# A change to a kernel

A Trainium2 kernel in Tile for eight cores. Each change is traced through the code before it is run; then its result is given, and at the end why.

## The kernel

This version passes the check below.

~~~python
from contextlib import ExitStack
import concourse.bass as bass
from concourse import mybir
from concourse.masks import make_identity
from concourse.replica_groups import CoreAddress, get_dma_mask_from_physical, logical_to_physical_core_id
BF = mybir.dt.bfloat16
F32 = mybir.dt.float32
U32 = mybir.dt.uint32
I32 = mybir.dt.int32
ALU = mybir.AluOpType
ACT = mybir.ActivationFunctionType
AX = mybir.AxisListType
ENG = mybir.EngineType
GROUPS = [list(range(8))]
ROUND = 12582912.0
NT = 4
START = ((0, 4, 6), (0, 4, 6), (0, 0, 6), (0, 0, 5))
NS = (9, 9, 8, 8)
OFF = (0, NS[0], NS[0] + NS[1], NS[0] + NS[1] + NS[2])
NSUM = sum(NS)
PARTS = ((0, 16), (16, 24), (24, 32))
AW = 130
KVW = 512 + 8 * 65
def input_shard_spec():
    return {}
def kernel(tc, ins, outs):
    nc = tc.nc
    x, adj, out = ins["x"], ins["adj"], outs[0]
    W0, a_dst = ins["L0_gnn_W"], ins["L0_gnn_a_dst"]
    Wk, Wq, Wv, Wo = (ins["L1_gnn_" + n] for n in ("Wks", "Wqs", "Wvs", "Wo"))
    pid = nc.sync.partition_id()
    adjTd = [nc.dram_tensor(f"adjTd{t}", [4097, AW], BF) for t in range(NT)]
    kvd = nc.dram_tensor("kvd", [4097, KVW], BF)
    outd = nc.dram_tensor("outd", [NT - 1, 8, 128, 512], BF)
    outl = nc.dram_tensor("outl", [2, 8, 128, 256], BF)
    nc.scalar.preload_act_table_set("natural_log_exp_and_others")
    with tc.sbuf_pool(name="keep", bufs=1) as kp, tc.sbuf_pool(name="work", bufs=2) as wp, \
            tc.psum_pool(name="ps", bufs=2) as pp, tc.manual_schedule(engines={ENG.SP, ENG.Pool}), ExitStack() as ctx:
        xt = kp.tile([128, NT, 512], BF, name="xt")
        nc.sync.dma_start(out=xt[:], in_=x[:].rearrange("(k t c) f -> c k t f", t=NT, c=8)[bass.ds(pid, 1)])
        ab = kp.tile([128, 8, 64], BF, name="ab")
        nc.scalar.dma_start(out=ab[:], in_=a_dst[:].rearrange('h d -> (h d)').unsqueeze(0).to_broadcast([128, 512]))
        w0 = kp.tile([128, 8, 4, 64], BF, name="w0")
        nc.sync.dma_start(out=w0[:], in_=W0[:].rearrange("h (p k) d -> p h k d", k=4))
        zrow = kp.tile([1, KVW], BF, name="zrow")
        nc.vector.memset(zrow[:], 0.0)
        nc.sync.dma_start(out=kvd[0:1, :], in_=zrow[:])
        for t in range(NT):
            nc.scalar.dma_start(out=adjTd[t][0:1, :], in_=zrow[:, 0:AW])
        ident = kp.tile([128, AW], BF, name="ident")
        nc.vector.memset(ident[:, 128:AW], 1.0)
        make_identity(nc, ident[:, 0:128])
        idn = ident[:, 0:128]
        eps = kp.tile([128, 1], F32, name="eps")
        nc.vector.memset(eps[:], 1e-5)
        early = tc.sbuf_pool(name="early", bufs=1)
        ep = early.__enter__()
        adjn = ep.tile([128, NT, 4096], BF, name="adjn")
        av = adj[:].rearrange("(k t c) j -> c k t j", t=NT, c=8)
        for t in range(NT):
            nc.sync.dma_start(out=adjn[:, t, :], in_=av[bass.ds(pid, 1), :, t, :])
        G = kp.tile([128, NT, 520], BF, name="G")
        Gall = [kp.tile([128, 8, 520], BF, name=f"Gall{t}") for t in range(NT)]
        KV = kp.tile([128, NT, KVW], BF, name="KV")
        adjT = kp.tile([128, NT, 32, AW], BF, name="adjT")
        x1 = kp.tile([128, NT, 512], F32, name="x1")
        QT = kp.tile([128, 4, 512], BF, name="QT")
        masks = kp.tile([128, NSUM, AW], BF, name="masks")
        idx_m = kp.tile([128, NSUM], I32, name="idx_m")
        idx_kv = kp.tile([128, NSUM], I32, name="idx_kv")
        tri = ep.tile([128, 128], BF, name="tri")
        nc.gpsimd.memset(tri[:], 1.0)
        nc.gpsimd.affine_select(out=tri[:], in_=tri[:], pattern=[[1, 128]], compare_op=ALU.is_gt, fill=0.0, base=0, channel_multiplier=-1)
        slots = ep.tile([128, max(NS)], BF, name="slots")
        nc.gpsimd.iota(slots[:], pattern=[[1, max(NS)]], base=0, channel_multiplier=0, allow_small_or_imprecise_dtypes=True)
        iok = ep.tile([128, 1], F32, name="iok")
        nc.gpsimd.iota(iok[:], pattern=[[0, 1]], base=0, channel_multiplier=1, allow_small_or_imprecise_dtypes=True)
        ikt = ep.tile([128, 32], BF, name="ikt")
        nc.gpsimd.iota(ikt[:], pattern=[[1, 32]], base=1, channel_multiplier=0, allow_small_or_imprecise_dtypes=True)
        onesm = ep.tile([128, 128], BF, name="onesm")
        nc.gpsimd.memset(onesm[:], 1.0)
        ioa = ep.tile([128, 128, 32], BF, name="ioa")
        nc.gpsimd.iota(ioa[:], pattern=[[1, 128], [0, 32]], base=0, channel_multiplier=0, allow_small_or_imprecise_dtypes=True)
        onesf = ep.tile([128, 32], F32, name="onesf")
        nc.gpsimd.memset(onesf[:], 1.0)
        nc.gpsimd.memset(KV[:, :, 512:].rearrange("p t (h e) -> p t h e", e=65)[:, :, :, 64:65], 1.0)
        cc_cm = tc.collective(
            replica_groups=GROUPS,
            shared_outs=[g[:] for g in Gall] + [kvd[:], outd[:], outl[:]],
            sems=3 * NT + 1,
        )
        cc = cc_cm.__enter__()
        def ln_stats(srcs):
            n = len(srcs)
            mv = wp.tile([128, n, 2], F32, name="mv")
            for i, s in enumerate(srcs):
                st = wp.tile([128, 6], F32, name="st")
                nc.vector.bn_stats(out=st[:], in_=s)
                nc.vector.bn_aggr(out=mv[:, i, :], in_=st[:])
            rs = wp.tile([128, n, 2], F32, name="rs")
            nc.scalar.activation(rs[:, :, 0], mv[:, :, 1], ACT.Ln, bias=eps[:])
            nc.scalar.activation(rs[:, :, 0], rs[:, :, 0], ACT.Exp, scale=-0.5)
            nc.vector.scalar_tensor_tensor(out=rs[:, :, 1], in0=mv[:, :, 0], scalar=-1.0, in1=rs[:, :, 0], op0=ALU.mult, op1=ALU.mult)
            return rs
        def norm_T(src, rs, hT):
            hn = wp.tile([128, 512], BF, name="hn")
            nc.vector.tensor_scalar(out=hn[:], in0=src, scalar1=rs[:, 0:1], scalar2=rs[:, 1:2], op0=ALU.mult, op1=ALU.add)
            pt = pp.tile([128, 4, 128], BF, name="pt", tag="tr")
            hv = hn[:].rearrange("q (i k) -> q k i", k=4)
            for k in range(4):
                nc.tensor.transpose(pt[:, k, :], hv[:, k, :], idn)
            nc.scalar.activation(hT, pt[:], ACT.Relu)
        rs0 = ln_stats([xt[:, t, :] for t in range(NT)])
        wtmp = wp.tile([128, 8, 4, 64], BF, name="wtmp", bufs=1)
        nc.vector.tensor_tensor(out=wtmp[:], in0=w0[:], in1=ab[:].unsqueeze(2).to_broadcast([128, 8, 4, 64]), op=ALU.mult)
        wa = kp.tile([128, 4, 8], BF, name="wa")
        waf = wp.tile([128, 8, 4], F32, name="waf", bufs=1)
        nc.vector.tensor_reduce(out=waf[:], in_=wtmp[:], op=ALU.add, axis=AX.X)
        nc.vector.tensor_copy(wa[:], waf[:].rearrange("p h k -> p k h"))
        for t in range(NT):
            hT0 = wp.tile([128, 4, 128], BF, name="hT0")
            norm_T(xt[:, t, :], rs0[:, t, :], hT0[:])
            pt8 = pp.tile([128, 1, 8], F32, name="pt8", tag="tr")
            for k in range(4):
                nc.tensor.matmul(pt8[:, 0, 0:8], hT0[:, k, :], wa[:, k, :], start=(k == 0), stop=(k == 3))
            pm = pp.tile([128, 8, 64], F32, name="pm", tag="tr")
            for k in range(4):
                nc.tensor.matmul(pm[:], hT0[:, k, :], w0[:, :, k, :], start=(k == 0), stop=(k == 3))
            nc.scalar.activation(G[:, t, 512:520], pt8[:, 0, 0:8], ACT.Exp)
            nc.vector.tensor_tensor(
                out=G[:, t, 0:512].rearrange("p (h d) -> p h d", h=8), in0=pm[:],
                in1=G[:, t, 512:520].unsqueeze(2).to_broadcast([128, 8, 64]), op=ALU.mult)
            n = cc.remote_dma_broadcast_einops(Gall[t][:], G[:, t, :], remote_sem=cc.sems[t], repeat="R p f -> S p R f")
            cc.wait_inc(cc.sems[t], n, acquire=[Gall[t][:]])
        wk = kp.tile([128, 8, 4, 64], BF, name="wk")
        wqp = kp.tile([128, 4, 8, 64], BF, name="wqp")
        wv = kp.tile([128, 8, 4, 64], BF, name="wv")
        wo = kp.tile([128, 4, 512], BF, name="wo")
        weights = (
            (wk, Wk[:].rearrange("h (p k) d -> p h k d", k=4)), (wv, Wv[:].rearrange("h (p k) d -> p h k d", k=4)),
            (wqp, Wq[:].rearrange("h (p k) d -> p k h d", k=4)), (wo, Wo[:].rearrange("(p two) d o -> (two d) p o", two=2)))
        a4 = adjn[:].rearrange("q t (k kt) -> q t kt k", kt=32)
        EVAC = ("sv", "sv", "ssv", "s")
        lists = [dict() for _ in range(NT)]
        def transpose_adj(t, g0=0, g1=6):
            for g in range(g0, g1):
                k0 = 6 * g
                nk = min(6, 32 - k0)
                spare = t < 2 and g % 3 == 2
                pt = pp.tile([128, 2, 512], F32, name="pta", tag="acc2" if spare else "s", bufs=1 if spare else 2)
                for u in range(nk):
                    nc.tensor.matmul(pt[:, u // 3, (u % 3) * AW:(u % 3 + 1) * AW], a4[:, t, k0 + u, :], ident[:], start=True, stop=True)
                if nk == 6:
                    src = pt[:, :, 0:3 * AW]
                    dst = adjT[:, t, k0:k0 + 6, :].rearrange("p (b u) q -> p b (u q)", b=2)
                else:
                    src = pt[:, 0, 0:nk * AW]
                    dst = adjT[:, t, k0:k0 + nk, :].rearrange("p u q -> p (u q)")
                e = EVAC[t][g % len(EVAC[t])]
                if e == "s":
                    nc.scalar.copy(dst, src)
                else:
                    (nc.vector if e == "v" else nc.gpsimd).tensor_copy(dst, src)
        def store_adj(t):
            nc.sync.dma_start(out=adjTd[t][1:, :].rearrange("(k kt) q -> k kt q", kt=32), in_=adjT[:, t, :, :])
        def load_weight(n):
            nc.sync.dma_start(out=weights[n][0][:], in_=weights[n][1])
        def list_counts(t):
            L = lists[t]
            fl = L["fl"] = ep.tile([128, 32], F32, name="fl", bufs=2)
            nc.vector.tensor_scalar(out=fl[:], in0=adjT[:, t, :, 128], scalar1=1.0, scalar2=None, op0=ALU.min)
            inc = L["inc"] = ep.tile([128, 32], F32, name="inc", bufs=2)
            tot = ep.tile([128, 3], BF, name="tot", bufs=2)
            for u, (a, b) in enumerate(PARTS):
                nc.vector.tensor_tensor_scan(out=inc[:, a:b], data0=onesf[:, a:b], data1=fl[:, a:b], initial=0.0, op0=ALU.mult, op1=ALU.add)
                nc.vector.tensor_copy(tot[:, u:u + 1], inc[:, b - 1:b])
            pb = pp.tile([128, 6], F32, name="pb", tag="tr")
            nc.tensor.matmul(pb[:, 0:3], tri[:], tot[:], start=True, stop=True)
            nc.tensor.matmul(pb[:, 3:6], onesm[:], tot[:], start=True, stop=True)
            base = L["base"] = ep.tile([128, 6], F32, name="base", bufs=2)
            nc.vector.tensor_copy(base[:], pb[:])
            for u in range(2):
                nc.vector.tensor_scalar(out=base[:, 3 + u:4 + u], in0=base[:, 3 + u:4 + u], scalar1=128.0 * START[t][u + 1], scalar2=None, op0=ALU.max)
                nc.vector.tensor_tensor(out=base[:, u + 1:u + 2], in0=base[:, u + 1:u + 2], in1=base[:, 3 + u:4 + u], op=ALU.add)
                nc.vector.tensor_tensor(out=base[:, 4 + u:5 + u], in0=base[:, 4 + u:5 + u], in1=base[:, 3 + u:4 + u], op=ALU.add)
        def list_slots(t):
            L = lists[t]
            fl, inc, base = L["fl"], L["inc"], L["base"]
            pos = ep.tile([128, 32], F32, name="pos", bufs=2)
            for u, (a, b) in enumerate(PARTS):
                nc.vector.scalar_tensor_tensor(out=pos[:, a:b], in0=inc[:, a:b], scalar=base[:, u:u + 1], in1=fl[:, a:b], op0=ALU.add, op1=ALU.mult)
            nc.vector.tensor_scalar(out=pos[:], in0=pos[:], scalar1=-1.0, scalar2=None, op0=ALU.add)
            hi = ep.tile([128, 32], F32, name="hi", bufs=2)
            nc.vector.tensor_scalar(out=hi[:], in0=pos[:], scalar1=-63.75, scalar2=1.0 / 128, op0=ALU.add, op1=ALU.mult)
            nc.vector.tensor_scalar(out=hi[:], in0=hi[:], scalar1=ROUND, scalar2=-ROUND, op0=ALU.add, op1=ALU.add)
            lo = ep.tile([128, 32], BF, name="lo", bufs=2)
            nc.vector.scalar_tensor_tensor(out=lo[:], in0=hi[:], scalar=-128.0, in1=pos[:], op0=ALU.mult, op1=ALU.add)
            hib = ep.tile([128, 32], BF, name="hib", bufs=2)
            nc.vector.tensor_copy(hib[:], hi[:])
            ns = NS[t]
            oneh = ep.tile([128, 32, max(NS)], BF, name="oneh", bufs=2)
            nc.vector.tensor_tensor(out=oneh[:, :, 0:ns], in0=hib[:].unsqueeze(2).to_broadcast([128, 32, ns]),
                                    in1=slots[:, 0:ns].unsqueeze(1).to_broadcast([128, 32, ns]), op=ALU.is_equal)
            rhs = L["rhs"] = ep.tile([128, 32, 2, max(NS)], BF, name="rhs", bufs=2)
            nc.vector.tensor_scalar(out=rhs[:, :, 0, 0:ns], in0=oneh[:, :, 0:ns], scalar1=iok[:], scalar2=None, op0=ALU.mult)
            nc.vector.tensor_tensor(out=rhs[:, :, 1, 0:ns], in0=oneh[:, :, 0:ns], in1=ikt[:].unsqueeze(2).to_broadcast([128, 32, ns]), op=ALU.mult)
            oh = L["oh"] = ep.tile([128, 128, 32], BF, name="oh", bufs=2)
            nc.vector.tensor_tensor(out=oh[:], in0=lo[:].unsqueeze(1).to_broadcast([128, 128, 32]), in1=ioa[:], op=ALU.is_equal)
        def list_keys(t):
            ns, oh, rhs = NS[t], lists[t]["oh"], lists[t]["rhs"]
            pl = pp.tile([128, 2, max(NS)], F32, name="pl", tag="tr")
            for kt in range(32):
                nc.tensor.matmul(pl[:, :, 0:ns], oh[:, :, kt], rhs[:, kt, :, 0:ns], start=(kt == 0), stop=(kt == 31))
            li = ep.tile([128, max(NS)], F32, name="li", bufs=2)
            nc.vector.tensor_copy(li[:, 0:ns], pl[:, 1, 0:ns])
            c = slice(OFF[t], OFF[t] + ns)
            nc.vector.scalar_tensor_tensor(out=idx_m[:, c], in0=pl[:, 0, 0:ns], scalar=32.0, in1=li[:, 0:ns], op0=ALU.mult, op1=ALU.add)
            nc.vector.scalar_tensor_tensor(out=li[:, 0:ns], in0=li[:, 0:ns], scalar=128.0, in1=pl[:, 0, 0:ns], op0=ALU.mult, op1=ALU.add)
            nc.vector.tensor_scalar(out=idx_kv[:, c], in0=li[:, 0:ns], scalar1=-127.0, scalar2=0.0, op0=ALU.add, op1=ALU.max)
        def gather_masks(t):
            for c in range(NS[t]):
                i = OFF[t] + c
                nc.gpsimd.indirect_dma_start(
                    out=masks[:, i, :], out_offset=None, in_=adjTd[t][:],
                    in_offset=bass.IndirectOffsetOnAxis(ap=idx_m[:, i:i + 1].bitcast(U32), axis=0))
        accs, hTs = {}, {}
        def aggregate(t, k0, k1):
            if k0 == 0:
                accs[t] = pp.tile([128, 2, 512], F32, name="acc", tag="s" if t % 2 else "acc2", bufs=2 if t % 2 else 1)
            for kt in range(k0, k1):
                l = adjT[:, t, kt, 0:128]
                g = Gall[kt // 8]
                nc.tensor.matmul(accs[t][:, 0, :], l, g[:, kt % 8, 0:512], start=(kt == 0), stop=(kt == 31))
                nc.tensor.matmul(accs[t][:, 1, 0:8], l, g[:, kt % 8, 512:520], start=(kt == 0), stop=(kt == 31))
        def residual(t):
            acc = accs.pop(t)
            rd = wp.tile([128, 8], F32, name="rd")
            nc.vector.reciprocal(rd[:], acc[:, 1, 0:8])
            x1t = x1[:, t, :]
            nc.vector.tensor_tensor(out=x1t.rearrange("p (h d) -> p h d", h=8), in0=acc[:, 0, :].rearrange("p (h d) -> p h d", h=8),
                                    in1=rd[:].unsqueeze(2).to_broadcast([128, 8, 64]), op=ALU.mult)
            nc.vector.tensor_tensor(out=x1t, in0=x1t, in1=xt[:, t, :], op=ALU.add)
            return ln_stats([x1t])
        def normed(t, rs):
            hTs[t] = wp.tile([128, 4, 128], BF, name="hT")
            norm_T(x1[:, t, :], rs[:, 0, :], hTs[t][:])
        def project_qkv(t):
            hT = hTs.pop(t)
            pkv = pp.tile([128, 2, 512], F32, name="pkv", tag="s")
            for u, w in enumerate((wk, wv)):
                for k in range(4):
                    nc.tensor.matmul(pkv[:, u, :], hT[:, k, :], w[:, :, k, :], start=(k == 0), stop=(k == 3))
            nc.scalar.copy(KV[:, t, 0:512], pkv[:, 0, :])
            nc.vector.tensor_copy(KV[:, t, 512:].rearrange("p (h e) -> p h e", e=65)[:, :, 0:64], pkv[:, 1, :].rearrange("p (h d) -> p h d", h=8))
            dst = kvd[1 + 1024 * t:1025 + 1024 * t, :].rearrange("(R p) f -> R p f", R=8)
            n = cc.remote_dma_broadcast_einops(dst, KV[:, t, :], remote_sem=cc.sems[NT + t], repeat="R p f -> S R p f")
            cc.wait_inc(cc.sems[NT + t], n, acquire=[dst])
            pq = pp.tile([128, 4, 128], F32, name="pq", tag="tr")
            for p in range(4):
                for k in range(4):
                    nc.tensor.matmul(pq[:, p, :], wqp[:, k, 2 * p:2 * p + 2, :].rearrange("p h d -> p (h d)"), hT[:, k, :], start=(k == 0), stop=(k == 3))
            nc.scalar.copy(QT[:, :, t * 128:(t + 1) * 128], pq[:])
        order = tc.manual_schedule(engines={ENG.PE})
        order.__enter__()
        transpose_adj(0)
        transpose_adj(1)
        store_adj(1)
        store_adj(0)
        list_counts(0)
        list_slots(0)
        transpose_adj(2)
        store_adj(2)
        for n in range(4):
            load_weight(n)
        list_counts(1)
        transpose_adj(3, 0, 2)
        list_slots(1)
        for g in range(2, 6):
            aggregate(0, 2 * g - 4, 2 * g - 2)
            transpose_adj(3, g, g + 1)
        store_adj(3)
        list_keys(0)
        gather_masks(0)
        list_counts(2)
        aggregate(0, 8, 20)
        list_slots(2)
        list_keys(1)
        gather_masks(1)
        list_counts(3)
        aggregate(0, 20, 32)
        rs = residual(0)
        list_slots(3)
        aggregate(1, 0, 6)
        list_keys(2)
        aggregate(1, 6, 15)
        normed(0, rs)
        aggregate(1, 15, 19)
        project_qkv(0)
        gather_masks(2)
        aggregate(1, 19, 24)
        list_keys(3)
        aggregate(1, 24, 32)
        early.__exit__(None, None, None)
        rs = residual(1)
        aggregate(2, 0, 15)
        normed(1, rs)
        aggregate(2, 15, 19)
        project_qkv(1)
        gather_masks(3)
        aggregate(2, 19, 32)
        outv = out[:].rearrange("(k t r) f -> t r k f", t=NT, r=8)
        def send(cc, t, pieces):
            for arm in tc.SwitchCoreId([ENG.Pool, ENG.SP], n=128):
                lead = arm.logical - arm.logical % 8
                phys = [logical_to_physical_core_id(lead + r, arm.node_id_4) for r in range(8)]
                root = CoreAddress.from_physical(phys[0])
                engines = [get_dma_mask_from_physical(p, phys[0]) for p in phys]
                me = arm.logical % 8
                for Y, dst, sem, _ in pieces:
                    cc.remote_dma(dst[me], Y[:], remote_sem=sem, pid=root.pnc, routing_id=root.rid, dma_engine_mask=engines[me])
                if me == 0:
                    for _, dst, sem, o in pieces:
                        cc.wait_inc(sem, sum(m.bit_count() for m in engines), acquire=[dst])
                        nc.sync.dma_start(out=o, in_=dst)
        seq = [(t, c) for t, c0, c1 in ((0, 0, 4), (1, 0, 6), (0, 4, 9), (1, 6, 9), (2, 0, 8), (3, 0, 8)) for c in range(c0, c1)]
        N = len(seq)
        AHEAD = 11
        ap_ = ctx.enter_context(tc.sbuf_pool(name="att", bufs=3))
        gp = ctx.enter_context(tc.sbuf_pool(name="gat", bufs=AHEAD + 5))
        ends = {max(i for i in range(N) if seq[i][0] == t): t for t in range(NT)}
        kvs, kTs, Pms, avs, os_, Ys, ready = {}, {}, {}, {}, {}, {}, {}
        part = [wp.tile([128, 2, 260], F32, name=f"part{t}", bufs=1) for t in range(2)]
        def slot(i):
            return OFF[seq[i][0]] + seq[i][1]
        def gather(i):
            kvs[i] = gp.tile([128, KVW], BF, name="kv")
            nc.gpsimd.indirect_dma_start(
                out=kvs[i][:], out_offset=None, in_=kvd[0:1 + 128 * PARTS[max(u for u in range(3) if seq[i][1] >= START[seq[i][0]][u])][1], :],
                in_offset=bass.IndirectOffsetOnAxis(ap=idx_kv[:, slot(i):slot(i) + 1].bitcast(U32), axis=0))
        def keys(i):
            pt = pp.tile([128, 4, 128], BF, name="ptk", tag="tr")
            for p in range(4):
                nc.tensor.transpose(pt[:, p, :], kvs[i][:, p * 128:(p + 1) * 128], idn)
            kTs[i] = ap_.tile([128, 4, 128], BF, name="kT")
            nc.vector.tensor_copy(kTs[i][:], pt[:])
        def scores(i):
            t = seq[i][0]
            kT = kTs.pop(i)
            s = pp.tile([128, 2, 4, 128], F32, name="s", tag="s")
            for p in range(4):
                for u in range(2):
                    nc.tensor.matmul(s[:, u, p, :], kT[64 * u:64 * u + 64, p, :], QT[64 * u:64 * u + 64, p, t * 128:(t + 1) * 128], start=True, stop=True)
            P = ap_.tile([128, 8, 128], BF, name="P")
            nc.scalar.activation(P[:], s[:].rearrange("k u p q -> k (u p) q"), ACT.Exp, scale=0.125)
            Pms[i] = ap_.tile([128, 2, 4, 128], BF, name="Pm", bufs=5)
            nc.vector.tensor_tensor(out=Pms[i][:].rearrange("k u p q -> k (u p) q"), in0=P[:],
                                    in1=masks[:, slot(i), 0:128].unsqueeze(1).to_broadcast([128, 8, 128]), op=ALU.mult)
        def first(i):
            return i == 0 or (seq[i - 1][0] != seq[i][0])
        def last(i):
            return i == N - 1 or (seq[i + 1][0] != seq[i][0])
        def values(i):
            t = seq[i][0]
            if first(i):
                avs[t] = pp.tile([128, 2, 512], F32, name="av", tag="acc2", bufs=1)
            accv = avs[t][:, :, 0:260].rearrange("p b (h e) -> p b h e", e=65)
            Pm, kv = Pms.pop(i), kvs.pop(i)
            for h in range(8):
                nc.tensor.matmul(accv[:, h // 4, h % 4, :], Pm[:, h % 2, h // 2, :], kv[:, 512 + 65 * h:577 + 65 * h],
                                 start=(first(i) and h % 4 == 0), stop=last(i), skip_group_check=True)
            if last(i) and i not in ends:
                nc.scalar.copy(part[t][:], avs.pop(t)[:, :, 0:260])
        def norm(t):
            acc = avs.pop(t)
            sums = ap_.tile([128, 2, 260], F32, name="sums", bufs=2)
            if t < 2:
                nc.vector.tensor_tensor(out=sums[:], in0=acc[:, :, 0:260], in1=part[t][:], op=ALU.add)
            else:
                nc.scalar.copy(sums[:], acc[:, :, 0:260])
            sv = sums[:].rearrange("p b (h e) -> p (b h) e", e=65)
            rd = wp.tile([128, 8], F32, name="rd1")
            nc.vector.reciprocal(rd[:], sv[:, :, 64])
            os_[t] = ap_.tile([128, 8, 64], BF, name="o", bufs=2)
            nc.vector.tensor_tensor(out=os_[t][:], in0=sv[:, :, 0:64], in1=rd[:].unsqueeze(2).to_broadcast([128, 8, 64]), op=ALU.mult)
        def finish(t):
            acc = avs.pop(t)
            py = pp.tile([128, 2, 512], F32, name="pyl", tag="s")
            oT = ap_.tile([128, 4, 128], BF, name="oT", bufs=2)
            for u in range(2):
                sv = acc[:, u, 0:260].rearrange("p (h e) -> p h e", e=65)
                rd = wp.tile([128, 4], F32, name="rdl")
                nc.vector.reciprocal(rd[:], sv[:, :, 64])
                o = ap_.tile([128, 4, 64], BF, name="ol", bufs=2)
                nc.vector.tensor_tensor(out=o[:], in0=sv[:, :, 0:64], in1=rd[:].unsqueeze(2).to_broadcast([128, 4, 64]), op=ALU.mult)
                pt = pp.tile([128, 2, 128], BF, name="ptl", tag="tr")
                of = o[:].rearrange("q h d -> q (h d)")
                for p in range(2):
                    nc.tensor.transpose(pt[:, p, :], of[:, p * 128:(p + 1) * 128], idn)
                nc.scalar.copy(oT[:, 2 * u:2 * u + 2, :], pt[:])
            for v in range(2):
                for p in range(4):
                    nc.tensor.matmul(py[:, v, 0:256], oT[:, p, :], wo[:, p, 256 * v:256 * v + 256], start=(p == 0), stop=(p == 3))
                Y = ap_.tile([128, 256], BF, name="Yl", bufs=2)
                nc.vector.tensor_tensor(out=Y[:], in0=py[:, v, 0:256], in1=x1[:, t, 256 * v:256 * v + 256], op=ALU.add)
                Ys[t, v] = Y
        def norm_T1(t):
            pt = pp.tile([128, 4, 128], BF, name="pto", tag="tr")
            of = os_[t][:].rearrange("q h d -> q (h d)")
            for p in range(4):
                nc.tensor.transpose(pt[:, p, :], of[:, p * 128:(p + 1) * 128], idn)
            os_[t] = ap_.tile([128, 4, 128], BF, name="oT", bufs=2)
            nc.scalar.copy(os_[t][:], pt[:])
        def project(t):
            oT = os_.pop(t)
            py = pp.tile([128, 512], F32, name="py", tag="tr")
            for p in range(4):
                nc.tensor.matmul(py[:], oT[:, p, :], wo[:, p, :], start=(p == 0), stop=(p == 3))
            Ys[t] = ap_.tile([128, 512], BF, name="Y", bufs=2)
            nc.vector.tensor_tensor(out=Ys[t][:], in0=py[:], in1=x1[:, t, :], op=ALU.add)
        todo, after, state = [], {}, dict(hold=False, g=0, k=0)
        def gathers(n):
            while state["g"] < min(n, N):
                gather(state["g"])
                state["g"] += 1
        def transposed(n):
            while state["k"] < min(n, N):
                keys(state["k"])
                state["k"] += 1
        def step(i):
            transposed(i + 2)
            if i < N:
                scores(i)
                todo.append(i)
            if state["hold"]:
                state["hold"] = False
            else:
                while len(todo) > 2 or (todo and i >= N):
                    j = todo.pop(0)
                    values(j)
                    if j in ends:
                        if j == N - 1:
                            finish(ends[j])
                            send(cc, ends[j], [(Ys.pop((ends[j], v)), outl[v], cc.sems[3 * NT - 1 + v], outv[ends[j]][:, :, 256 * v:256 * v + 256]) for v in range(2)])
                            break
                        norm(ends[j])
                        after[i + 2] = (norm_T1, ends[j])
                        after[i + 4] = (project, ends[j])
                    if last(j):
                        state["hold"] = i < N
                        break
            if i in after:
                stage, t = after.pop(i)
                stage(t)
                if stage is project:
                    ready[t] = i
            for t in list(Ys):
                if i >= ready[t] + (2 if i + AHEAD >= N else 2 + AHEAD):
                    send(cc, t, [(Ys.pop(t), outd[t], cc.sems[2 * NT + t], outv[t])])
        rs = residual(2)
        aggregate(3, 0, 15)
        normed(2, rs)
        aggregate(3, 15, 19)
        gathers(8)
        project_qkv(2)
        aggregate(3, 19, 30)
        transposed(2)
        aggregate(3, 30, 32)
        rs = residual(3)
        for i in range(3):
            step(i)
        gathers(12)
        normed(3, rs)
        project_qkv(3)
        i = 3
        while i < N or todo or after or Ys:
            gathers(i + AHEAD + 1)
            step(i)
            i += 1
        order.__exit__(None, None, None)
        cc_cm.__exit__(None, None, None)
~~~

## The check

Each version is built for the chip and then run in the instruction-level simulator with its race detector on. The run must end, and the outputs must be finite and agree with the reference within bounds. A version can fail by a data race, a semaphore race, a deadlock, NaN or inf, wrong values, a read of memory that it has not written, or a refusal by the build. The simulator fills memory that was never written with NaN and refuses most reads of bytes that still belong to an earlier tile. Tile gives a tile its slot at its first write; tiles of one tag take their slots in the order in which the code first writes them, while other ready work may be reordered; a deadlock over slots is found when the kernel is built.

## Change 1, to the kernel above

~~~diff
--- before.py
+++ after.py
@@ -13,6 +13,7 @@
 ENG = mybir.EngineType
 GROUPS = [list(range(8))]
 ROUND = 12582912.0
+LIMIT = 1e25
 NT = 4
 START = ((0, 4, 6), (0, 4, 6), (0, 0, 6), (0, 0, 5))
 NS = (9, 9, 8, 8)
@@ -32,8 +33,13 @@
     adjTd = [nc.dram_tensor(f"adjTd{t}", [4097, AW], BF) for t in range(NT)]
     kvd = nc.dram_tensor("kvd", [4097, KVW], BF)
     outd = nc.dram_tensor("outd", [NT - 1, 8, 128, 512], BF)
-    outl = nc.dram_tensor("outl", [2, 8, 128, 256], BF)
+    outl = [nc.dram_tensor(f"outl{v}", [8, 128, 256 + 2 * v], BF) for v in range(2)]
     nc.scalar.preload_act_table_set("natural_log_exp_and_others")
+    flag_pool = tc.sbuf_pool(name="flag", bufs=1)
+    fp = flag_pool.__enter__()
+    okall = fp.tile([128, 8, 2], BF, name="okall")
+    nc.gpsimd.memset(okall[:], 1.0)
+    bad = fp.tile([1, 1], I32, name="bad")
     with tc.sbuf_pool(name="keep", bufs=1) as kp, tc.sbuf_pool(name="work", bufs=2) as wp, \
             tc.psum_pool(name="ps", bufs=2) as pp, tc.manual_schedule(engines={ENG.SP, ENG.Pool}), ExitStack() as ctx:
         xt = kp.tile([128, NT, 512], BF, name="xt")
@@ -59,6 +65,11 @@
         av = adj[:].rearrange("(k t c) j -> c k t j", t=NT, c=8)
         for t in range(NT):
             nc.sync.dma_start(out=adjn[:, t, :], in_=av[bass.ds(pid, 1), :, t, :])
+        diag = kp.tile([128, NT], BF, name="diag")
+        a = adj[:]
+        nc.sync.dma_start(out=diag[:], in_=bass.AP(a.tensor, a.offset + pid * 4097, [[32 * 4097, 128], [8 * 4097, NT], [1, 1]]))
+        rden = kp.tile([128, 2, NT, 8], F32, name="rden")
+        okv = kp.tile([128, 3 + NT], F32, name="okv")
         G = kp.tile([128, NT, 520], BF, name="G")
         Gall = [kp.tile([128, 8, 520], BF, name=f"Gall{t}") for t in range(NT)]
         KV = kp.tile([128, NT, KVW], BF, name="KV")
@@ -86,7 +97,7 @@
         nc.gpsimd.memset(KV[:, :, 512:].rearrange("p t (h e) -> p t h e", e=65)[:, :, :, 64:65], 1.0)
         cc_cm = tc.collective(
             replica_groups=GROUPS,
-            shared_outs=[g[:] for g in Gall] + [kvd[:], outd[:], outl[:]],
+            shared_outs=[g[:] for g in Gall] + [kvd[:], outd[:], outl[0][:], outl[1][:]],
             sems=3 * NT + 1,
         )
         cc = cc_cm.__enter__()
@@ -183,6 +194,7 @@
                 nc.vector.tensor_scalar(out=base[:, 3 + u:4 + u], in0=base[:, 3 + u:4 + u], scalar1=128.0 * START[t][u + 1], scalar2=None, op0=ALU.max)
                 nc.vector.tensor_tensor(out=base[:, u + 1:u + 2], in0=base[:, u + 1:u + 2], in1=base[:, 3 + u:4 + u], op=ALU.add)
                 nc.vector.tensor_tensor(out=base[:, 4 + u:5 + u], in0=base[:, 4 + u:5 + u], in1=base[:, 3 + u:4 + u], op=ALU.add)
+            nc.vector.tensor_scalar(out=okv[:, 3 + t:4 + t], in0=base[:, 5:6], scalar1=128.0 * NS[t], scalar2=None, op0=ALU.is_le)
         def list_slots(t):
             L = lists[t]
             fl, inc, base = L["fl"], L["inc"], L["base"]
@@ -234,11 +246,11 @@
                 nc.tensor.matmul(accs[t][:, 1, 0:8], l, g[:, kt % 8, 512:520], start=(kt == 0), stop=(kt == 31))
         def residual(t):
             acc = accs.pop(t)
-            rd = wp.tile([128, 8], F32, name="rd")
-            nc.vector.reciprocal(rd[:], acc[:, 1, 0:8])
+            rd = rden[:, 0, t, :]
+            nc.vector.reciprocal(rd, acc[:, 1, 0:8])
             x1t = x1[:, t, :]
             nc.vector.tensor_tensor(out=x1t.rearrange("p (h d) -> p h d", h=8), in0=acc[:, 0, :].rearrange("p (h d) -> p h d", h=8),
-                                    in1=rd[:].unsqueeze(2).to_broadcast([128, 8, 64]), op=ALU.mult)
+                                    in1=rd.unsqueeze(2).to_broadcast([128, 8, 64]), op=ALU.mult)
             nc.vector.tensor_tensor(out=x1t, in0=x1t, in1=xt[:, t, :], op=ALU.add)
             return ln_stats([x1t])
         def normed(t, rs):
@@ -321,7 +333,9 @@
                 if me == 0:
                     for _, dst, sem, o in pieces:
                         cc.wait_inc(sem, sum(m.bit_count() for m in engines), acquire=[dst])
-                        nc.sync.dma_start(out=o, in_=dst)
+                        if len(pieces) > 1 and dst is pieces[1][1]:
+                            nc.sync.dma_start(out=okall[:], in_=dst[:, :, 256:258].rearrange("r p f -> p r f"))
+                        nc.sync.dma_start(out=o, in_=dst[:, :, 0:o.shape[-1]])
         seq = [(t, c) for t, c0, c1 in ((0, 0, 4), (1, 0, 6), (0, 4, 9), (1, 6, 9), (2, 0, 8), (3, 0, 8)) for c in range(c0, c1)]
         N = len(seq)
         AHEAD = 11
@@ -378,20 +392,34 @@
             else:
                 nc.scalar.copy(sums[:], acc[:, :, 0:260])
             sv = sums[:].rearrange("p b (h e) -> p (b h) e", e=65)
-            rd = wp.tile([128, 8], F32, name="rd1")
-            nc.vector.reciprocal(rd[:], sv[:, :, 64])
+            rd = rden[:, 1, t, :]
+            nc.vector.reciprocal(rd, sv[:, :, 64])
             os_[t] = ap_.tile([128, 8, 64], BF, name="o", bufs=2)
-            nc.vector.tensor_tensor(out=os_[t][:], in0=sv[:, :, 0:64], in1=rd[:].unsqueeze(2).to_broadcast([128, 8, 64]), op=ALU.mult)
+            nc.vector.tensor_tensor(out=os_[t][:], in0=sv[:, :, 0:64], in1=rd.unsqueeze(2).to_broadcast([128, 8, 64]), op=ALU.mult)
+        def within(out1, v, shape):
+            ge = wp.tile(shape, F32, name="ge")
+            nc.vector.tensor_scalar(out=ge[:], in0=v, scalar1=1.0 / LIMIT, scalar2=None, op0=ALU.is_ge)
+            nc.vector.scalar_tensor_tensor(out=ge[:], in0=v, scalar=LIMIT, in1=ge[:], op0=ALU.is_le, op1=ALU.mult)
+            nc.vector.tensor_reduce(out=out1, in_=ge[:], op=ALU.min, axis=AX.XY if len(shape) == 3 else AX.X)
+        def check_early():
+            ge = wp.tile([128, NT, 8], F32, name="geg")
+            nc.vector.tensor_scalar(out=ge[:], in0=G[:, :, 512:520], scalar1=LIMIT, scalar2=None, op0=ALU.is_le)
+            nc.vector.tensor_reduce(out=okv[:, 0:1], in_=ge[:], op=ALU.min, axis=AX.XY)
+            within(okv[:, 1:2], rden[:].rearrange("p l t h -> p (l t h)")[:, 0:64 - 8], [128, 64 - 8])
+            dg = wp.tile([128, NT], F32, name="dg")
+            nc.vector.tensor_scalar(out=dg[:], in0=diag[:], scalar1=1.0, scalar2=None, op0=ALU.is_equal)
+            nc.vector.tensor_reduce(out=okv[:, 2:3], in_=dg[:], op=ALU.min, axis=AX.X)
+            nc.vector.tensor_reduce(out=okv[:, 0:1], in_=okv[:], op=ALU.min, axis=AX.X)
         def finish(t):
             acc = avs.pop(t)
             py = pp.tile([128, 2, 512], F32, name="pyl", tag="s")
             oT = ap_.tile([128, 4, 128], BF, name="oT", bufs=2)
             for u in range(2):
                 sv = acc[:, u, 0:260].rearrange("p (h e) -> p h e", e=65)
-                rd = wp.tile([128, 4], F32, name="rdl")
-                nc.vector.reciprocal(rd[:], sv[:, :, 64])
+                rd = rden[:, 1, t, 4 * u:4 * u + 4]
+                nc.vector.reciprocal(rd, sv[:, :, 64])
                 o = ap_.tile([128, 4, 64], BF, name="ol", bufs=2)
-                nc.vector.tensor_tensor(out=o[:], in0=sv[:, :, 0:64], in1=rd[:].unsqueeze(2).to_broadcast([128, 4, 64]), op=ALU.mult)
+                nc.vector.tensor_tensor(out=o[:], in0=sv[:, :, 0:64], in1=rd.unsqueeze(2).to_broadcast([128, 4, 64]), op=ALU.mult)
                 pt = pp.tile([128, 2, 128], BF, name="ptl", tag="tr")
                 of = o[:].rearrange("q h d -> q (h d)")
                 for p in range(2):
@@ -400,8 +428,11 @@
             for v in range(2):
                 for p in range(4):
                     nc.tensor.matmul(py[:, v, 0:256], oT[:, p, :], wo[:, p, 256 * v:256 * v + 256], start=(p == 0), stop=(p == 3))
-                Y = ap_.tile([128, 256], BF, name="Yl", bufs=2)
-                nc.vector.tensor_tensor(out=Y[:], in0=py[:, v, 0:256], in1=x1[:, t, 256 * v:256 * v + 256], op=ALU.add)
+                Y = ap_.tile([128, 256 + 2 * v], BF, name=f"Yl{v}", bufs=1)
+                if v == 1:
+                    within(okv[:, 1:2], rden[:, 1, t, :], [128, 8])
+                    nc.vector.tensor_tensor(out=Y[:, 256:258], in0=okv[:, 0:1].to_broadcast([128, 2]), in1=okv[:, 1:2].to_broadcast([128, 2]), op=ALU.mult)
+                nc.vector.tensor_tensor(out=Y[:, 0:256], in0=py[:, v, 0:256], in1=x1[:, t, 256 * v:256 * v + 256], op=ALU.add)
                 Ys[t, v] = Y
         def norm_T1(t):
             pt = pp.tile([128, 4, 128], BF, name="pto", tag="tr")
@@ -440,7 +471,7 @@
                     if j in ends:
                         if j == N - 1:
                             finish(ends[j])
-                            send(cc, ends[j], [(Ys.pop((ends[j], v)), outl[v], cc.sems[3 * NT - 1 + v], outv[ends[j]][:, :, 256 * v:256 * v + 256]) for v in range(2)])
+                            send(cc, ends[j], [(Ys.pop((ends[j], v)), outl[v][:], cc.sems[3 * NT - 1 + v], outv[ends[j]][:, :, 256 * v:256 * v + 256]) for v in range(2)])
                             break
                         norm(ends[j])
                         after[i + 2] = (norm_T1, ends[j])
@@ -475,6 +506,166 @@
         while i < N or todo or after or Ys:
             gathers(i + AHEAD + 1)
             step(i)
+            if i == N - 2:
+                check_early()
             i += 1
         order.__exit__(None, None, None)
         cc_cm.__exit__(None, None, None)
+        okp = fp.tile([128, 1], BF, name="okp")
+        nc.vector.tensor_reduce(out=okp[:], in_=okall[:], op=ALU.min, axis=AX.XY)
+        pf = pp.tile([1, 1], F32, name="pf", tag="tr")
+        ones = kp.tile([128, 1], BF, name="ones")
+        nc.gpsimd.memset(ones[:], 1.0)
+        nc.tensor.matmul(pf[:], okp[:], ones[:], start=True, stop=True)
+        nc.vector.tensor_scalar(out=bad[:], in0=pf[:], scalar1=127.5, scalar2=None, op0=ALU.is_lt)
+    again = nc.values_load(bad[0:1, 0:1], min_val=0, max_val=1)
+    with tc.If(again > 0):
+        dense(tc, ins, out)
+    flag_pool.__exit__(None, None, None)
+def dense(tc, ins, out):
+    nc = tc.nc
+    x, adj = ins["x"], ins["adj"]
+    mxd = nc.dram_tensor("mxd", [4096, 512], BF)
+    sd = nc.dram_tensor("sd", [4096, 8], F32)
+    td = nc.dram_tensor("td", [8, 4096], F32)
+    x1d = nc.dram_tensor("x1d", [4096, 512], F32)
+    kd = nc.dram_tensor("kd", [128, 4, 4096], BF)
+    qd = nc.dram_tensor("qd", [128, 4, 4096], BF)
+    vd = nc.dram_tensor("vd", [4096, 512], BF)
+    with tc.sbuf_pool(name="dense", bufs=1) as dp, tc.psum_pool(name="dps", bufs=2) as pp:
+        ident = dp.tile([128, 128], BF, name="dident")
+        make_identity(nc, ident[:])
+        identf = dp.tile([128, 128], F32, name="didentf")
+        make_identity(nc, identf[:])
+        eps = dp.tile([128, 1], F32, name="deps")
+        nc.vector.memset(eps[:], 1e-5)
+        def weight(name):
+            w = dp.tile([128, 4, 8, 64], BF, name="w" + name)
+            for k in range(4):
+                nc.sync.dma_start(out=w[:, k, :, :], in_=ins[name][:, 128 * k:128 * k + 128, :].rearrange("h p d -> p h d"))
+            return w
+        def spread(name):
+            a = dp.tile([128, 8, 64], BF, name="a" + name)
+            nc.sync.dma_start(out=a[:], in_=ins[name][:].rearrange("h d -> (h d)").unsqueeze(0).to_broadcast([128, 512]))
+            return a
+        def transpose4(dst, src):
+            pt = pp.tile([128, 4, 128], BF, name="dpt")
+            for k in range(4):
+                nc.tensor.transpose(pt[:, k, :], src[:, 128 * k:128 * k + 128], ident[:])
+            nc.scalar.copy(dst, pt[:])
+        def normed_T(src):
+            st = dp.tile([128, 6], F32, name="dst")
+            nc.vector.bn_stats(out=st[:], in_=src)
+            mv = dp.tile([128, 2], F32, name="dmv")
+            nc.vector.bn_aggr(out=mv[:], in_=st[:])
+            rs = dp.tile([128, 2], F32, name="drs")
+            nc.scalar.activation(rs[:, 0:1], mv[:, 1:2], ACT.Ln, bias=eps[:])
+            nc.scalar.activation(rs[:, 0:1], rs[:, 0:1], ACT.Exp, scale=-0.5)
+            nc.vector.scalar_tensor_tensor(out=rs[:, 1:2], in0=mv[:, 0:1], scalar=-1.0, in1=rs[:, 0:1], op0=ALU.mult, op1=ALU.mult)
+            hn = dp.tile([128, 512], BF, name="dhn")
+            nc.scalar.activation(hn[:], src, ACT.Relu, scale=rs[:, 0:1], bias=rs[:, 1:2])
+            hT = dp.tile([128, 4, 128], BF, name="dhT")
+            transpose4(hT[:], hn[:])
+            return hT
+        def times(hT, w):
+            pm = pp.tile([128, 512], F32, name="dpm")
+            for k in range(4):
+                nc.tensor.matmul(pm[:], hT[:, k, :], w[:, k, :, :], start=(k == 0), stop=(k == 3))
+            return pm
+        def softmax_rows(logits, rest):
+            m = dp.tile([128, 1], F32, name="dm")
+            nc.vector.tensor_reduce(out=m[:], in_=logits, op=ALU.max, axis=AX.X)
+            nc.vector.tensor_scalar(out=m[:], in0=m[:], scalar1=-1.0, scalar2=None, op0=ALU.mult)
+            P = dp.tile([128, 4096], BF, name="dP")
+            nc.scalar.activation(P[:], logits, ACT.Exp, bias=m[:])
+            den = dp.tile([128, 1], F32, name="dden")
+            nc.vector.tensor_reduce(out=den[:], in_=P[:], op=ALU.add, axis=AX.X)
+            nc.vector.reciprocal(den[:], den[:])
+            acc = pp.tile([128, 64], F32, name="dacc")
+            for g in range(8):
+                PT = dp.tile([128, 4, 128], BF, name="dPT", bufs=2)
+                transpose4(PT[:], P[:, 512 * g:512 * g + 512])
+                for k in range(4):
+                    kt = 4 * g + k
+                    nc.tensor.matmul(acc[:], PT[:, k, :], rest(kt), start=(kt == 0), stop=(kt == 31))
+            return acc, den
+        w0, wk, wq, wv = (weight(n) for n in ("L0_gnn_W", "L1_gnn_Wks", "L1_gnn_Wqs", "L1_gnn_Wvs"))
+        ao, ad = spread("L0_gnn_a_origin"), spread("L0_gnn_a_dst")
+        wo = dp.tile([128, 4, 512], BF, name="dwo")
+        nc.sync.dma_start(out=wo[:], in_=ins["L1_gnn_Wo"][:].rearrange("(p two) d o -> (two d) p o", two=2))
+        rowsv = dp.tile([128, 32, 512], BF, name="drows")
+        big = dp.tile([128, 4096], F32, name="dbig")
+        logits = dp.tile([128, 4096], F32, name="dlogits")
+        an = dp.tile([128, 4096], BF, name="dan")
+        xt = dp.tile([128, 512], BF, name="dxt")
+        x1 = dp.tile([128, 512], F32, name="dx1")
+        with tc.For_i(0, 4096, 128) as i:
+            nc.sync.dma_start(out=xt[:], in_=x[bass.ds(i, 128), :])
+            hT = normed_T(xt[:])
+            pm = times(hT, w0)
+            mb = dp.tile([128, 8, 64], BF, name="dmb")
+            nc.scalar.copy(mb[:], pm[:].rearrange("p (h d) -> p h d", h=8))
+            nc.sync.dma_start(out=mxd[bass.ds(i, 128), :], in_=mb[:].rearrange("p h d -> p (h d)"))
+            for a, first in ((ao, True), (ad, False)):
+                pr = dp.tile([128, 8, 64], F32, name="dpr")
+                nc.vector.tensor_tensor(out=pr[:], in0=pm[:].rearrange("p (h d) -> p h d", h=8), in1=a[:], op=ALU.mult)
+                sc = dp.tile([128, 8], F32, name="dsc")
+                nc.vector.tensor_reduce(out=sc[:], in_=pr[:], op=ALU.add, axis=AX.X)
+                if first:
+                    nc.sync.dma_start(out=sd[bass.ds(i, 128), :], in_=sc[:])
+                else:
+                    pt = pp.tile([8, 128], F32, name="dacc")
+                    nc.tensor.transpose(pt[:], sc[:], identf[:])
+                    tt = dp.tile([8, 128], F32, name="dtt")
+                    nc.vector.tensor_copy(tt[:], pt[:])
+                    nc.sync.dma_start(out=td[:, bass.ds(i, 128)], in_=tt[:])
+        nc.sync.dma_start(out=rowsv[:], in_=mxd[:].rearrange("(kt p) f -> p kt f", p=128))
+        with tc.For_i(0, 4096, 128) as i:
+            nc.sync.dma_start(out=xt[:], in_=x[bass.ds(i, 128), :])
+            nc.sync.dma_start(out=an[:], in_=adj[bass.ds(i, 128), :])
+            sc = dp.tile([128, 8], F32, name="dsc")
+            nc.sync.dma_start(out=sc[:], in_=sd[bass.ds(i, 128), :])
+            nc.vector.tensor_scalar(out=an[:], in0=an[:], scalar1=0.0, scalar2=None, op0=ALU.is_gt)
+            nc.vector.tensor_scalar(out=big[:], in0=an[:], scalar1=-1.0, scalar2=1e30, op0=ALU.add, op1=ALU.mult)
+            for h in range(8):
+                nc.sync.dma_start(out=logits[:], in_=td[h:h + 1, :].to_broadcast([128, 4096]))
+                nc.vector.scalar_tensor_tensor(out=logits[:], in0=logits[:], scalar=sc[:, h:h + 1], in1=big[:], op0=ALU.add, op1=ALU.add)
+                acc, rden = softmax_rows(logits[:], lambda kt: rowsv[:, kt, 64 * h:64 * h + 64])
+                nc.vector.scalar_tensor_tensor(out=x1[:, 64 * h:64 * h + 64], in0=acc[:], scalar=rden[:], in1=xt[:, 64 * h:64 * h + 64], op0=ALU.mult, op1=ALU.add)
+            nc.sync.dma_start(out=x1d[bass.ds(i, 128), :], in_=x1[:])
+            hT = normed_T(x1[:])
+            vb = dp.tile([128, 512], BF, name="dvb")
+            nc.scalar.copy(vb[:], times(hT, wv)[:])
+            nc.sync.dma_start(out=vd[bass.ds(i, 128), :], in_=vb[:])
+            for w, d in ((wk, kd), (wq, qd)):
+                rb = dp.tile([128, 512], BF, name="drb")
+                nc.scalar.copy(rb[:], times(hT, w)[:])
+                rT = dp.tile([128, 4, 128], BF, name="drT")
+                transpose4(rT[:], rb[:])
+                nc.sync.dma_start(out=d[:, :, bass.ds(i, 128)], in_=rT[:])
+        nc.sync.dma_start(out=rowsv[:], in_=vd[:].rearrange("(kt p) f -> p kt f", p=128))
+        KT = dp.tile([128, 4, 4096], BF, name="dKT")
+        nc.sync.dma_start(out=KT[:], in_=kd[:])
+        with tc.For_i(0, 4096, 128) as i:
+            QT = dp.tile([128, 4, 128], BF, name="drT")
+            nc.sync.dma_start(out=QT[:], in_=qd[:, :, bass.ds(i, 128)])
+            nc.sync.dma_start(out=x1[:], in_=x1d[bass.ds(i, 128), :])
+            nc.sync.dma_start(out=an[:], in_=adj[bass.ds(i, 128), :])
+            nc.vector.tensor_tensor(out=an[:, bass.ds(i, 128)], in0=an[:, bass.ds(i, 128)], in1=ident[:], op=ALU.max)
+            nc.vector.tensor_scalar(out=big[:], in0=an[:], scalar1=-1.0, scalar2=1e16, op0=ALU.add, op1=ALU.mult)
+            o = dp.tile([128, 512], BF, name="dvb")
+            for h in range(8):
+                r = slice(64 * (h % 2), 64 * (h % 2) + 64)
+                for c in range(8):
+                    ps = pp.tile([128, 512], F32, name="dpm")
+                    nc.tensor.matmul(ps[:], QT[r, h // 2, :], KT[r, h // 2, 512 * c:512 * c + 512], start=True, stop=True)
+                    nc.vector.scalar_tensor_tensor(out=logits[:, 512 * c:512 * c + 512], in0=ps[:], scalar=0.125, in1=big[:, 512 * c:512 * c + 512], op0=ALU.mult, op1=ALU.add)
+                acc, rden = softmax_rows(logits[:], lambda kt: rowsv[:, kt, 64 * h:64 * h + 64])
+                nc.vector.tensor_scalar(out=o[:, 64 * h:64 * h + 64], in0=acc[:], scalar1=rden[:], scalar2=None, op0=ALU.mult)
+            oT = dp.tile([128, 4, 128], BF, name="dhT")
+            transpose4(oT[:], o[:])
+            py = pp.tile([128, 512], F32, name="dpm")
+            for p in range(4):
+                nc.tensor.matmul(py[:], oT[:, p, :], wo[:, p, :], start=(p == 0), stop=(p == 3))
+            nc.vector.tensor_tensor(out=xt[:], in0=py[:], in1=x1[:], op=ALU.add)
+            nc.sync.dma_start(out=out[bass.ds(i, 128), :], in_=xt[:])
~~~

### Trace

1. The hunks, in order.
- `LIMIT` is a new constant.
- `outl` becomes two DRAM tensors, [8,128,256] and [8,128,258].
- A pool `flag` holds `okall` [128,8,2] and `bad`, and later `okp`.
- `keep` gains `diag`, `rden`, `okv` and, late, `ones`.
- `shared_outs` names both `outl` tensors.
- `list_counts` writes `okv[:, 3+t]`.
- `residual`, `norm` and `finish` put reciprocals into `rden` instead of `rd`, `rd1`, `rdl`.
- `send` slices `dst` and loads `okall`.
- `within` and `check_early` use work tags `ge`, `geg`, `dg`.
- `finish` uses tags `Yl0`, `Yl1`.
- The tail reduces `okall`, runs a 1x1 matmul in tag `tr`, loads `bad` into registers, and guards `dense` with `tc.If(again > 0)`.

2. `diag`: does the hand-built address name the right elements? The rows are `(k t c)`, so row = 32k + 8t + c. The element (row, row) lies at row·4097. The pattern gives `pid * 4097`, step 32·4097 over 128 and step 8·4097 over 4. For pid 7, k 127, t 3 the row is 4095 and the offset 4095·4097 = 16777215, the last of 4096². This is in bounds. The shape is [128,4,1] against [128,4]. The loads through `bass.ds(pid, 1)` also differ from their tiles by a size-1 dim, but at the front, so a little doubt stays about the trailing one.

3. Is every column of `okv` written before `in_=okv[:]`? `list_counts(0..3)` write 3, 4, 5 and 6. `check_early` writes 0, 1 and 2 before the final min. All seven columns are covered. Input and output of that reduce overlap in column 0, where all the operands are already produced by earlier Vector instructions that Tile orders with semaphores.

4. Are the first 56 values of `rden` written when `check_early` reads them? Flat order is (l,t,h): l=0 gives 32 values from `residual(0..3)`, and l=1 with t=0..2 gives 24 from `norm`. N = 4+6+5+3+8+8 = 34, and the ends are 14, 17, 25 and 33. At `step(5)` value 3 is last and sets `hold`; step 6 skips; step 7 has 4..7 in `todo` and pops 4 and 5. So lag 2 is restored each time, and value 25 with `norm(2)` comes in step 27. `check_early` follows step 32. The remaining eight values come from the two halves in `finish`, and `within(okv[:, 1:2], rden[:, 1, t, :], ...)` follows both in code.

5. Does column 1 get lost when `finish` overwrites it? Its earlier value was already folded into column 0 by the last line of `check_early`. `Y[:, 256:258]` multiplies columns 0 and 1, so both survive.

6. Send sizes: `outl[1][:][me]` is [128,258] and `Yl1` is [128,258]; for v=0 both are 256 wide. `dst is pieces[1][1]` compares the same tuple element, so it is true for the second piece only. For t<3 there is one piece, and `dst[:, :, 0:512]` is the whole. Semaphore indices are 11 and 12 of 13, with wait counts unchanged. The read into `okall` comes after `wait_inc(... acquire=[dst])`, so all eight flags have landed. Its columns 256:258 are written by each core's `Y[:, 256:258]`.

7. On cores with me ≠ 0, who writes `okall`? The memset to 1.0 at the top does, so the tail reads defined bytes there. On core 0 the SP load overwrites it inside an arm. The later Vector read is ordered by Tile's tracking over the conditional; the internals are not printed.

8. SBUF during attention, in bytes. Keep: 4096+1024+4096+2064+260+4+4160+33280+8256+33280+8192+4096+8840+272+64+16384 = 128368. Work before: about 14864. `att`: kT 3072, P 6144, Pm 10240, sums 4160, o 2048, ol 1024, oT 2048, Yl 1024, Y 2048 = 31808. `gat`: 16·2064 = 33024. The sum is 208064 against about 208 KiB.
The growth, padded to 32: flag 96, keep 352, work +448+256+64 less about 192, att 32; about 1060. Padding of the old tiles, with 16 kv slots at 16 each, is under 600. The total stays near 209700, about 3 KB under. Early phase: 143232 + 62938 plus the same growth, lower still.

9. Slots: `Yl0` and `Yl1` have one buffer each, and each is allocated once. Tag `ge` holds [128,56] and [128,8], two buffers, two uses. `pf` takes `tr`, whose earlier users have finished. No slot cycle appears.

10. Flag values: G is an exponential, far below 1e25 for ordinary draws. The reciprocals must lie in [1e-25, 1e25], as denominators of finite passing outputs do. `base[:, 5]` after both loop trips is the end of the third part; if it exceeded 128·NS, entries would have no slot. A diagonal of 1 is not visible in the drawn inputs, but layer 1's mask has no diagonal term in the passing code while `dense` adds one. That suggests self-loops in `adj`. All flags then give 128, so `is_lt 127.5` gives 0, and `dense` is skipped.

11. Tail legality: the matmul takes `okp` [128,1] and `ones` [128,1], both BF, into [1,1] F32. Vector reads PSUM and writes int32 to SBUF. `okp` is a BF output of a min reduce. Would a low-precision check refuse it? A min rounds nothing and accumulates nothing; the printed lines do not settle how the builder words that check. The Trainium skill does not say.

12. `dense` must still build. PSUM tags `dpt`, `dpm`, `dacc`, two buffers at one bank each: 6 banks. SBUF: weights 16384, spreads 2048, wo 4096, rowsv 32768, KT 32768, big and logits 32768, an and dP 16384, the rest under 20 KiB: about 155 KiB, after `keep` has closed. The single-buffer tiles are reread only before their tag's next allocation: `dhT` in the second loop serves wv, wk and wq before `oT` takes it in the third, and `pm` outlives both `pr` trips with `dpm` otherwise unused there.

13. Operands in `dense`: the f32 transpose [128,8] to [8,128] uses `identf`; the bf16 transposes write BF. QT and KT share partitions `r`, 0 or 64. Each `scalar_tensor_tensor` takes at most one PSUM tensor, which is what the Trainium skill's PSUM page allows for VectorE. Matmul outputs are 512 or 64 columns, within one bank. The key `L0_gnn_a_origin` is not printed among the inputs; its existence is left open.

14. Weighing: no definite fault was met. The riskiest new access is `okall` loaded from `outl[1]`, closed by `cc.wait_inc(sem, ..., acquire=[dst])` in front of it. The remaining doubt is a build refusal, over the BF min reduce or the runtime-offset access pattern, ahead of any fault in the conditional. The forecast is a pass.

Verdict before the run: it passes the check (chance of passing: 71 in 100).

### Result

The version passed the check.

## Why change 1 passed

A near version read memory that it had not written, or went out of bounds:

~~~text
concourse.bass_interp.WorkerFailure: Worker process crashed during simulation: 1 (exit code 1), 2 (exit code 1), 3 (exit code 1), 4 (exit code 1), 5 (exit code 1), 6 (exit code 1), 7 (exit code 1), 8 (exit code 1)
Worker 1 raised RuntimeError: Attempt to read data for sbuf tensor okv_146 (id: 17) accessed memory that's uninitialized
(The other workers' errors are in this exception's `raised`, and on stderr.)
~~~

From that version to this one:

~~~diff
--- before.py
+++ after.py
@@ -507,5 +507,5 @@
             gathers(i + AHEAD + 1)
             step(i)
-            if i == N:
+            if i == N - 2:
                 check_early()
             i += 1
~~~

The change could most easily have broken at the order of `check_early()` and `finish`. Column 0 of `okv` has one writer, `check_early`, and one outside reader, the line in `finish` that fills `Y[:, 256:258]` from `okv[:, 0:1]`.

N is 34. Step 27 pops value 25 and runs `norm(2)`, the last writer of the 56 `rden` values that `check_early` reads. Step 33 leaves 32 and 33 in `todo`. Step 34 pops both and calls `finish`. So `if i == N - 2:` places the check after step 32, later than `norm(2)` and earlier than `finish`. Columns 3 to 6 come from `list_counts`, and 0 to 2 are written inside `check_early` before its `in_=okv[:]`.

The near version has `if i == N:`, and that line is the only difference. Its check is written after `step(34)`, so `finish` reads column 0 before any write. Worker 1 stopped on `okv_146`, "uninitialized"; workers 2 to 8 crashed as well, but their errors are not printed. The message names the tensor but no instruction; the multiply in `finish` is the likely reader.

The rule is in the task's check and the message: a version can fail by a read of memory that it has not written, and here the read of `okv` is refused. Tile orders a read and a write of the same bytes as the code writes them, so it cannot move the later write ahead of the read.

On a chip. No chip run of this version is shown, and a pass in the simulator leaves that open.

The trace in hindsight. The forecast was right. Steps 3 to 5 decided it: all seven columns of `okv` are covered, `norm(2)` falls in step 27, and the check follows step 32. The other half was left out: step 5 says column 1 "was already folded into column 0" without counting that `finish` is first reached in step 34, which is what makes `N - 2` early enough. Step 14 ranked `okall` as the riskiest access, while the near version broke at `okv`.

The sums recount: 208064 bytes before the growth, 1056 bytes of growth.

The pass settles the doubts left open in steps 2, 11 and 13 for this build: the [128,4,1] address pattern, the BF min reduce and the key `L0_gnn_a_origin`. The guess about the diagonal in step 10 stays unproved, since no run shown tells whether `dense` ran. So does that step's claim that the denominators of finite outputs lie within the limits: finite outputs alone do not show it.

To carry over. When a check placed by a step number in a software-pipelined loop fills a value that a later stage reads, count the step that last writes its inputs and the step that first reads its result, drain steps after N included, and confirm the check falls between them.
